# A change to a kernel

A Trainium2 kernel in raw Bass. Each change is traced through the code before it is run; then its result is given, and at the end why.

## The inputs

From the reference program:

~~~python
kernel_name = 'mk_gps_d1_gnn_r32_6e814c'
~~~

The reference program's inputs, by name, type and shape:

~~~text
x: float32 [3125, 256]
src: int32 [50000]
dst: int32 [50000]
L0_gnn_W: float32 [8, 256, 256]
L0_gnn_att_src: float32 [8, 256]
L0_gnn_att_dst: float32 [8, 256]
L0_gnn_bias_gat: float32 [8, 256]
L0_gnn_gate_weights: float32 [8]
L0_gnn_ln_gamma: float32 [256]
L0_gnn_ln_beta: float32 [256]
L0_gnn_Wo: float32 [256, 256]
L0_gnn_bo: float32 [256]
L0_mix_w_norm1: float32 [256]
L0_mix_w_qkv: float32 [256, 768]
L0_mix_w_out: float32 [256, 256]
L0_mix_b_out: float32 [256]
L0_mix_w_norm2: float32 [256]
L0_ffn_gate_w: float32 [256, 16]
L0_ffn_gate_b: float32 [16]
L0_ffn_w1: float32 [16, 256, 512]
L0_ffn_b1: float32 [16, 512]
L0_ffn_w2: float32 [16, 512, 256]
L0_ffn_b2: float32 [16, 256]
L0_ffn_gamma: float32 [256]
L0_ffn_beta: float32 [256]
~~~

## The kernel

This version passes the check below. Parts that the changes do not touch are left out, as marked.

~~~python
from contextlib import ExitStack
import concourse.bass as bass
from concourse import mybir
P = 128
N, D, H = 3125, 256, 8
KD = D // P
NT = -(-N // P)
NP = NT * P
LAST = N - (NT - 1) * P
NE = 50000
CHUNKS = -(-NE // P)
DW = P // H
WINDOWS = -(-N // DW)
STEPS = CHUNKS + WINDOWS - 1
G, HG = 16, 8
GROUPS = -(-STEPS // G)
SJ = -(-(GROUPS * G) // P)
SP_ = SJ * P
ONE, AS = D, D + 1
# ... lines 20 to 27 left out
HD = D // QH
E, F, FK = 16, 512, 512 // P
# ... lines 30 to 38 left out
AX = mybir.AxisListType
ds = bass.ds
class Count:
    def __init__(self, sem, n=1, base=0):
        self.sem, self.n, self.base = sem, n, base
# ... lines 44 to 49 left out
def wait(eng, count, t, k=None):
    v = count.at(t, k)
    if not isinstance(v, int) or v > 0:
        eng.wait_ge(count.sem, v)
# ... lines 54 to 74 left out
def tile(T, t, lo, hi):
    return T[:, t, lo:hi] if isinstance(t, int) else T[:, ds(t, 1), lo:hi].rearrange("p t f -> p (t f)")
# ... lines 77 to 82 left out
class Line:
    def __init__(self, sem):
        self.sem, self.n = sem, 0
# ... lines 86 to 88 left out
    def do(self, ins):
        ins.then_inc(self.sem, 1)
        self.n += 1
        self.eng.wait_ge(self.sem, self.n)
class Loads:
    def __init__(self, sem):
        self.sem, self.n = sem, 0
    def expect(self, n):
        self.n += n
    def wait(self, eng, but=0):
        eng.wait_ge(self.sem, 16 * (self.n - but))
def build(nc, a, out):
    with ExitStack() as top:
        def dram(name, shape, dt=F32):
            return nc.dram_tensor(name, shape, dt, kind="Internal").ap()
        def sb(name, shape, dt=F32, ctx=top):
            return ctx.enter_context(nc.sbuf_tensor(name, shape, dt))
        def ps(ctx, name, shape=(P, 512)):
            return ctx.enter_context(nc.psum_tensor(name, list(shape), F32))
        def sem(name):
            return top.enter_context(nc.semaphore(name))
# ... lines 110 to 114 left out
        cst = sb("cst", [P, 4 * P + 16 + SJ + 2 * NT + 1 + HG * H + 2 * E + 2 * P + G + 1])
        ident, tri, ones, same_win = (cst[:, i * P:(i + 1) * P] for i in range(4))
        o = 4 * P
        iota16, step_no = cst[:, o:o + 16], cst[:, o + 16:o + 16 + SJ]
        o += 16 + SJ
# ... lines 120 to 140 left out
        gw = sb("gw", [P, H], ctx=node_ctx)
        WoT = sb("WoT", [P, KD, D], ctx=node_ctx)
        gwb = sb("gwb", [P, D], ctx=node_ctx)
        bob = sb("bob", [P, D], ctx=node_ctx)
        ms = sb("ms", [P, NT], ctx=node_ctx)
        v_chain = Line(sem("v_chain"))
        consts = Loads(sem("consts_loaded"))
        moves = Loads(sem("sp_moved"))
        s_gate = sem("s_gate")
        edge_ctx = ExitStack()
        srcT = sb("srcT", [P, CHUNKS], U32, edge_ctx)
        step_tab = sb("step_tab", [1, SP_ // G, TAB], I32, edge_ctx)
        free_at = sb("free_at", [1, CHUNKS], I32, edge_ctx)
        step_chunk = dram("step_chunk", (2, SP_), I32)
        stepT = sb("stepT", [P, 4, SP_], ctx=edge_ctx)
        dlocT, lastT, keepT, joinT = (stepT[:, i, :] for i in range(4))
# ... lines 157 to 162 stand in the diff
            ends = sb("ends", [1, 3, C1], ctx=ctx)
            junk = sb("junk", [P, C1], ctx=ctx)
            may_go = sb("may_go", [1, CHUNKS], ctx=ctx)
            cs = sb("cs", [P, 6, SJ], ctx=ctx)
            cnt = sb("cnt", [P, 2], ctx=ctx)
            place_of = sb("place_of", [P, 2], ctx=ctx)
            by_tile = sb("by_tile", [P, 2, NT], ctx=ctx)
            gsd = sb("gsd", [P, SJ, P + 2], I32, ctx)
            turns = sb("turns", [P, SJ, P + 1], ctx=ctx)
            flags = sb("flags", [P, SJ, P + 1], ctx=ctx)
            sc = sb("sc", [P, 4, SJ], ctx=ctx)
            flagged = sem("flagged")
            tab = sb("tab", [P, SJ, 3, P], ctx=ctx)
# ... lines 176 to 185 left out
            gmx = sb("gmx", [P, 2], ctx=ctx)
# ... lines 187 to 192 left out
            xT = sb("xT", [P, 2, KD, P], ctx=ctx)
            ez = sb("ez", [P, 2, 2 * D], ctx=ctx)
            mz = sb("mz", [P, 2, 2 * D], ctx=ctx)
            qk = sb("qk", [P, 2, 2 * D], ctx=ctx)
            vv = sb("vv", [P, 2, KD, P + 1], ctx=ctx)
            pT = [ps(ctx, f"pT{c}") for c in range(2)]
            pQ = [ps(ctx, f"pQ{c}") for c in range(2)]
# ... lines 200 to 207 stand in the diff
            pj = [pT[0], pT[1], pQ[0], pQ[1], pV[0]]
            pw4 = [pQ[0], pQ[1], pV[0], pV[1]]
            ones_in, v_W, v_gw, v_stat = sem("ones_in"), sem("v_W"), sem("v_gw"), sem("v_stat")
            a_gw, a_rs = sem("a_gw"), sem("a_rs")
            normed, copied, xT_ps, xT_sb = (Count(sem(n)) for n in ("normed", "copied", "xT_ps", "xT_sb"))
            qkv_ps, elu_e, v_sb = Count(sem("qkv_ps")), Count(sem("elu_e")), Count(sem("v_sb"), 2)
            qk_sb, a_sb, kv_done = Count(sem("qk_sb"), 2), Count(sem("a_sb"), 2), Count(sem("kv_done"))
            qT_ps, qT_sb = Count(sem("qT_ps")), Count(sem("qT_sb"))
            with nc.Block() as block:
                @block.sync
                def _(sp):
                    sp.dma_start(cst[:, :], a["cst"][:, :]).then_inc(consts.sem, 16)
                    sp.dma_start(end_i[:, :], a["chunk_end"][:, :]).then_inc(consts.sem, 16)
                    sp.dma_start(ends[:, 2, :], a["chunk_no"][:, :]).then_inc(consts.sem, 16)
                    sp.dma_start(srcT[:, :], a["src_T"][:, :]).then_inc(consts.sem, 16)
                    consts.wait(sp)
                    for k in range(KD):
                        sp.dma_start(W[:, k, :, :], a["W"][:, k * P:(k + 1) * P, :].rearrange("h p d -> p h d")).then_inc(s_W, 16)
# ... lines 226 to 231 stand in the diff
                        sp.sem_inc(s_gate, 1)
                        wait(sp, copied, t)
                        sp.sem_inc(s_gate, 1)
                        sp.dma_start(row(node_rows, t), tile(xna, t, 0, RW)).then_inc(moves.sem, 16)
                    def store_flags(t, c, r):
                        if isinstance(t, int) and 7 <= t < 7 + SJ:
                            j = t - 7
# ... lines 239 to 243 left out
                    moves.expect(NT + 1 + SJ)
                    moves.wait(sp)
                @block.gpsimd
                def _(pool):
# ... lines 248 to 250 left out
                    for j in range(SJ):
                        pool.indirect_dma_start(gsd[:, j, :], None, a["dst_chunk"][:, :], at_row(rowc[:, 0, j:j + 1])).then_inc(s_gsd, 16)
                    pool.wait_ge(s_gsd, 16 * SJ)
                    with nc.allow_non_contiguous_dma(reason="a word of each step"):
                        pool.dma_start(step_chunk[0, :].rearrange("(p j) -> p j", j=SJ), rowc[:, 0, :].bitcast(I32)).then_inc(s_chunk_row, 16)
                        pool.dma_start(step_chunk[1, :].rearrange("(p j) -> p j", j=SJ), gsd[:, :, P + 1]).then_inc(s_chunk_row, 16)
# ... lines 257 to 259 left out
                def _(act):
                    consts.wait(act)
# ... lines 262 to 264 left out
                    act.dma_start(gw[:, :], a["gate_weights"].partition_broadcast(P)).then_inc(s_wq, 16)
# ... lines 266 to 289 left out
                    def vs(t, c, r):
                        wait(act, kv_done, t - 2)
                        act.sem_inc(s_gate, 1)
                        for g in range(KD):
                            act.activation(vv[:, c, g, 0:P], pV[c][:, g * P:(g + 1) * P], ACT.Copy, scale=col(rr, t)).then_inc(v_sb.sem, 1)
                    act.wait_ge(v_gw, 1)
                    act.activation(gw[:, :], gw[:, :], ACT.Exp, bias=gmx[:, 0:1], accum_out=gmx[:, 1:2]).then_inc(a_gw, 1)
                    act.wait_ge(v_stat, NT + 3)
                    def qTs(t, c, r):
                        wait(act, qT_ps, t)
                        act.activation(qT[:, :, t * P:(t + 1) * P] if isinstance(t, int) else qT[:, :, ds(t * P, P)],
                                       pq[:, 0:D].rearrange("p (k f) -> p k f", k=KD), ACT.Copy).then_inc(qT_sb.sem, 1)
                    pipeline(act, NT, [(3, qTs), (0, copies), (1, exps), (1, vs)])
                @block.tensor
                def _(pe):
                    consts.wait(pe)
                    pe.wait_ge(end_ready, 1)
                    pe.matmul(pE[:, 0:C1], ones[0:1, :], ends[:, 1, :], start=True, stop=True).then_inc(ends_ps, 1)
                    pe.matmul(pW[:, 0:C1], ones[0:1, :], ends[:, 0, :], start=True, stop=True).then_inc(ends_ps, 1)
# ... lines 309 to 322 left out
                    for j in range(2 * H):
                        k, h = j // H, j % H
                        pe.wait_ge(a_wq, j // 2 + 1)
                        for d in range(KD):
                            mm = pe.matmul(pq[:, 2 * j:2 * j + 2], WT[:, k, h, d, :], attT[:, d, h, :], start=(d == 0), stop=(d == KD - 1))
# ... lines 328 to 336 left out
                    def qkv(t, c, r):
# ... lines 338 to 344 left out
                        for k in range(KD):
                            pe.matmul(pV[c][:, 0:D], xT[:, c, k, :], wq[:, k, 2 * D:3 * D], start=(k == 0), stop=(k == KD - 1))
                        for k in range(KD):
                            mm = pe.matmul(pV[c][:, D:D + 2 * H], xT[:, c, k, :], V[:, k, :], start=(k == 0), stop=(k == KD - 1))
                        mm.then_inc(qkv_ps.sem, 1)
                    def kv(t, c, r):
# ... lines 351 to 353 left out
                        m = LAST if last else P
                        for g in range(KD):
                            mm = pe.matmul(pK[:, g, :], qk[0:m, c, D + g * P:D + (g + 1) * P], vv[0:m, c, g, :],
                                           start=first and g == 0, stop=last, skip_group_check=True)
                        mm.then_inc(kv_done.sem, 1)
                        wait(pe, qT_sb, t - 1)
                        for k in range(KD):
# ... lines 361 to 366 stand in the diff
                        for i, plane in enumerate((tab[:, j, 0, :], turns[:, j, 1:P + 1], tab[:, j, 1, :], tab[:, j, 2, :])):
                            mm = pe.transpose(pj[j][:, i * P:(i + 1) * P], plane, ident)
                        mm.then_inc(tabs_ps, 1)
                @block.vector
                def _(dve):
                    line = v_chain.on(dve)
                    dve.memset(eps[:, 0:1], LN_EPS)
                    dve.memset(eps[:, 1:2], RMS_EPS)
                    dve.memset(eps[:, 2:3], 0.0)
                    line.do(dve.memset(vv[:, :, :, P:P + 1], 1.0))
                    consts.wait(dve)
                    line.do(dve.tensor_scalar(end_i[:, :], end_i[:, :], 4, None, ALU.arith_shift_right))
                    line.do(dve.tensor_scalar(ends[:, 0, :], end_i[:, :], -1.0, float(WINDOWS - 1), ALU.mult, ALU.add))
# ... lines 380 to 382 left out
                    for j in range(SJ):
# ... lines 384 to 405 left out
                    for j in range(5):
                        dve.wait_ge(s_x[j], 16)
# ... lines 408 to 419 left out
                    line.do(dve.reciprocal(rs[:, :], rs[:, :]))
# ... lines 421 to 423 left out
                    dve.reciprocal(rr[:, :], rr[:, :]).then_inc(v_stat, 1)
                    dve.wait_ge(v_stat, NT + 3)
                    dve.wait_ge(s_wq, 48)
                    line.do(dve.tensor_reduce(gmx[:, 0:1], gw[:, :], AX.X, ALU.max))
                    dve.tensor_scalar(gmx[:, 0:1], gmx[:, 0:1], -1.0, None, ALU.mult).then_inc(v_gw, 1)
                    dve.wait_ge(steps_ps, 2)
                    dve.tensor_copy(V[:, :, :].rearrange("p k (i h) -> p k h i", i=2), pq[:, 0:4 * H].rearrange("p (k h i) -> p k h i", h=H, i=2)).then_inc(v_W, 1)
# ... lines 431 to 434 left out
                    def elu(t, c, r):
# ... lines 436 to 442 left out
                        dve.tensor_scalar(tile(xna, t, AS, AS + H), pV[c][:, D:D + H], 0.0, None, ALU.add).then_inc(a_sb.sem, 1)
                        dve.tensor_scalar(tile(ad, t, 0, H), pV[c][:, D + H:D + 2 * H], 0.0, None, ALU.add).then_inc(a_sb.sem, 1)
                    def flag_turns():
                        dve.wait_ge(s_gsd, 16 * SJ)
                        dve.memset(turns[:, :, P:P + 1], 1.0)
                        line.do(dve.tensor_tensor(turns[:, :, 0:P], gsd[:, :, 1:P + 1], gsd[:, :, 0:P], ALU.not_equal))
                    def flag_values():
                        dve.tensor_scalar(flags[:, :, :], turns[:, :, :], -BIG, None, ALU.mult).then_inc(flagged, 1)
                        line.do(dve.tensor_tensor(sc[:, 0, :], gsd[:, :, 1], cs[:, 3, :], ALU.subtract))
                    def step_codes():
# ... lines 453 to 455 left out
                    def step_joins():
# ... lines 457 to 459 left out
                    def step_planes(j):
                        def part():
                            dve.tensor_scalar(tab[:, j, 0, :], gsd[:, j, 1:P + 1], cs[:, 3, j:j + 1], None, ALU.subtract)
                            dve.tensor_scalar(tab[:, j, 1, :], ones, sc[:, 2, j:j + 1], None, ALU.mult)
                            dve.tensor_scalar(tab[:, j, 2, :], ones, sc[:, 3, j:j + 1], None, ALU.mult).then_inc(tabs, 1)
                        return part
                    def chunk_part(i, lo, hi):
                        def part():
                            dve.wait_ge(s_chunk_row, 48)
                            by_step = chunk_row[:, i, :].rearrange("o (q s j) -> o j q s", s=G, j=SJ)
                            for j in range(lo, hi):
                                g = slice(j * P // G, (j + 1) * P // G)
                                if i == 0:
                                    line.do(dve.tensor_scalar(step_tab[:, g, G], by_step[:, j, :, G - 1], 1.0, None, ALU.add))
# ... lines 474 to 488 stand in the diff
                        for b in range(P // HD):
                            s = slice(b * HD, (b + 1) * HD)
                            dve.tensor_copy(kvd[s, g, b * HD:(b + 1) * HD], pK[s, g, b * HD:(b + 1) * HD])
                            dve.tensor_copy(kvd[s, g, P + b:P + b + 1], pK[s, g, P:P + 1])
                    for j in range(SJ):
                        dve.wait_ge(tabs_ps, j + 1)
                        s = slice(j * P, (j + 1) * P)
                        line.do(dve.tensor_copy(stepT[:, :, s], pj[j][:, :].rearrange("p (i n) -> p i n", i=4)))
                    line.do(dve.tensor_scalar(firstT[:, :], keepT, slot_code, None, ALU.is_equal))
                    line.do(dve.scalar_tensor_tensor(out=keepT, in0=keepT, scalar=2.0 * DW, in1=firstT[:, :], op0=ALU.is_ge, op1=ALU.subtract))
        md_rows = dram("md_rows", (SP_ * DW, 2 * H))
        ad_step = dram("ad_step", (SP_, P))
        MW = HG * (H + 1)
        top_rows = dram("top_rows", (GROUPS * G, DW * MW + H + 1))
        with ExitStack() as ctx:
            gad = sb("gad", [P, SJ, P], ctx=ctx)
            adsd = sb("adsd", [P, SP_ // HG, H], ctx=ctx)
            s_gad = sem("s_gad")
            moves.expect(2)
# ... lines 508 to 517 left out
            after = sb("after", [P, P], ctx=ctx)
# ... lines 519 to 521 left out
            pick1 = sb("pick1", [P, G], ctx=ctx)
            car = sb("car", [P, V2, 1], ctx=ctx)
            shr = sb("shr", [P, V2, 2], ctx=ctx)
            shm = sb("shm", [P, V2, G], ctx=ctx)
            rsc = sb("rsc", [P, V2, G], ctx=ctx)
            pexp = sb("pexp", [P, V2, G, H], ctx=ctx)
            topl = sb("topl", [P, V2, G, H + 1], ctx=ctx)
            topd = sb("topd", [P, V2, 2, MW], ctx=ctx)
# ... lines 530 to 536 stand in the diff
            mm_ = sb("mm", [P, SJ, P], ctx=ctx)
            resetT = sb("resetT", [P, SP_], ctx=ctx)
            mall = flat[:, 0:SP_]
            mdT = flat[:, SP_:3 * SP_].rearrange("p (j d i h) -> p j d i h", d=DW, i=2, h=H)
            pM, pS, pC = ps(ctx, "pM"), ps(ctx, "pS"), ps(ctx, "pC")
            pO = [ps(ctx, f"pO{i}") for i in range(PB)]
            eq_ps, z_ps_ = pM[:, 0:2 * P], pM[:, 2 * P:3 * P]
            ex_ps, tl_ps, td_ps = pS[:, 0:P], pS[:, P:2 * P], pS[:, 2 * P:2 * P + 2 * MW]
# ... lines 545 to 551 stand in the diff
            sq = sb("sq", [P, D], ctx=ctx)
            hx = sb("hx", [P, 2, D], ctx=ctx)
# ... lines 554 to 563 stand in the diff
            fetched, as_in = sem("fetched"), Count(sem("as_in"))
            masks, eqT_ps, eqT_sb = qkv_ps.then(NT, 2), normed.then(NT), copied.then(NT)
            z_ps, z_low, z_sb, stat = elu_e.then(NT), Count(sem("z_low")), v_sb.then(NT), Count(sem("stat"), 9)
            lm_in, chain_ps, share, rs_ps = qk_sb.then(NT), a_sb.then(NT, 2), Count(sem("share"), 2), kv_done.then(NT)
            turned, p_in, tl_in = Count(sem("turned"), 2), Count(sem("p_in")), qT_ps.then(NT)
            td_in_ps, td_in = Count(sem("td_in_ps")), qT_sb.then(NT)
            pw_in, prod, acced, den_in = Count(sem("pw_in"), 2), Count(sem("prod"), G, 1 + AHEAD * G), Count(sem("acced"), G), Count(sem("den_in"))
            md_ps, md_sb = Count(sem("md_ps")), Count(sem("md_sb"))
            UPTO, CHAIN, AFTER, CARRY, TOP, LESS, SCALE, KEEP, LASTS = range(1, 10)
            def groups(stages):
                for tau in range(GROUPS + max(lag for lag, _ in stages)):
# ... lines 575 to 580 stand in the diff
                return T[:, g * G:(g + n) * G]
            def turns_of(k):
                return PARTS * 16 * (k // V3)
            adsd_moves = moves.n
            with nc.Block() as block:
                @block.gpsimd
                def _(pool):
                    for j in range(SJ):
# ... lines 589 to 603 left out
                def _(dve):
# ... lines 605 to 607 left out
                    dve.memset(ml[:, SJ - 1, :, :], 0.0)
                    line.do(dve.memset(co[:, 0:1], -BIG))
                    line.do(dve.memset(acc[:, V3 - 1, HG - 1, :], 0.0))
                    def mask_eq(g):
# ... lines 612 to 614 left out
                    def mask_ad(g):
# ... lines 616 to 637 left out
                    def max_carry(g):
# ... lines 639 to 642 left out
                    def max_top(g):
# ... lines 644 to 646 left out
                    def max_less(g):
                        wait(dve, stat, g, TOP)
                        dve.tensor_scalar(shr[:, g % V2, 0:1], car[:, g % V2, :], top_[:, g % V2, 0:1], 0.0, ALU.subtract, ALU.min).then_inc(stat.sem, 1)
                    def old_scale(g):
# ... lines 651 to 668 left out
                    def accumulate(s):
                        def stage(g):
                            k, n = 2 * g + s // HG, g * G + s
                            if s % HG == 0 and k >= V3:
                                dve.wait_ge(s_agg[k % V3], turns_of(k))
                                wait(dve, den_in, k - V3)
                            wait(dve, prod, g, s + 1)
                            if n:
                                dve.wait_ge(acced.sem, n)
                            if s == 0:
                                wait(dve, stat, g, KEEP)
                            before = acc[:, k % V3, s % HG - 1, 0:D + 1] if s % HG else acc[:, (k - 1) % V3, HG - 1, 0:D + 1]
# ... lines 681 to 700 stand in the diff
                            line.do(dve.tensor_scalar(resetT[:, :], resetT[:, :], -1.0, BIG, ALU.add, ALU.mult))
                    def heads(g):
                        if g == GROUPS - 1:
                            dve.wait_ge(s_top, 16 * (GROUPS + SJ))
                            line.do(dve.tensor_scalar(has[:, :, :], ml[:, :, :, H], -1.0, BIG, ALU.add, ALU.mult))
                            dve.tensor_tensor(mm_[:, :, :].rearrange("p j (d h) -> p j d h", h=H), ml[:, :, :, 0:H], has[:, :, :].unsqueeze(3).to_broadcast([P, SJ, DW, H]),
                                              ALU.add).then_inc(md_sb.sem, 1)
# ... lines 708 to 710 left out
                    def z_sum(t):
# ... lines 712 to 714 left out
                    def z_inverse(t):
                        wait(dve, on_sb, t, 1)
                        dve.reciprocal(rz[:, QH:2 * QH], rz[:, 0:QH]).then_inc(on_sb.sem, 1)
                    @node_tile
                    def divide(t):
                        wait(dve, on_sb, t, 2)
                        for g in range(KD):
                            ins = dve.tensor_tensor(on[:, g * P:(g + 1) * P].rearrange("p (b m) -> p b m", m=HD), z_of[:, g, 0:P].rearrange("p (b m) -> p b m", m=HD),
# ... lines 723 to 729 stand in the diff
                        s = slice(j * 4 * P, min((j + 1) * 4 * P, SP_))
                        before = mall[:, 4 * P - 1:4 * P] if j else -BIG
                        ins = dve.tensor_tensor_scan(mall[:, s], resetT[:, s], (pM, pX)[j][:, 0:s.stop - s.start], before, ALU.add, ALU.max)
                        if j:
                            ins.then_inc(md_sb.sem, 1)
                        else:
                            line.do(ins)
                    for i in (1, 0):
                        wait(dve, md_ps, 2 - i)
                        for j in range(2):
                            n = slice(j * 4, min((j + 1) * 4, SJ))
                            ins = dve.tensor_copy(mdT[:, n, :, i, :], pO[2 - 2 * i + j][:, 0:(n.stop - n.start) * P].rearrange("p (j d h) -> p j d h", d=DW, h=H))
                        ins.then_inc(md_sb.sem, 1)
                @block.scalar
                def _(act):
                    def copy_as(g):
# ... lines 746 to 751 left out
                        for s in range(G):
                            ins = act.activation(asb[:, g % V2, s, :], rows[:, ds(at[s], 1), AS:AS + H].rearrange("p c h -> p (c h)"), ACT.Copy)
                        ins.then_inc(as_in.sem, 1)
# ... lines 755 to 784 left out
                    def keep_den(i):
                        def stage(g):
                            k = 2 * g + i
                            wait(act, acced, g, (i + 1) * HG)
                            act.activation(dall[:, k * HG:(k + 1) * HG], acc[:, k % V3, :, D], ACT.Copy).then_inc(den_in.sem, 1)
# ... lines 790 to 804 left out
                    groups([(1, mean_square), (1, copy_h), (1, fifth), (1, last_flags), (1, last_max), (3, keep_den(0)), (3, keep_den(1)), (1, shrink), (1, exps), (0, copy_eq),
                            (1, copy_top), (0, copy_on), (0, copy_as)])
                @block.tensor
                def _(pe):
                    pe.sem_inc(prod.sem, 1)
                    def eq_turn(g):
# ... lines 811 to 815 left out
                    def scores(g):
# ... lines 817 to 823 left out
                    def last_heads(g):
# ... lines 825 to 827 left out
                    def carries(g):
                        wait(pe, stat, g, CHAIN)
                        pe.matmul(car_ps, same_head[0:H, :], co[:, g * G:g * G + G], start=True, stop=True).then_inc(chain_ps.sem, 1)
                    def turn_back(g):
# ... lines 832 to 847 left out
                    def product(lo, hi):
                        def stage(g):
                            for s in range(lo, hi):
                                n = g * G + s
                                if s % 4 == 0:
                                    at[:] = nc.values_load_multi_w_load_instructions(step_tab[0:1, g, s:s + 4], engines=(mybir.EngineType.PE,), min_val=0, max_val=RING - 1,
                                                                                  skip_runtime_bounds_check_because="a chunk's slot")[1]
                                    if s % HG == 0:
                                        wait(pe, pw_in, g, s // HG + 1)
                                        pe.sem_inc(s_gate, 1)
                                if n >= PB:
                                    pe.wait_ge(acced.sem, n - PB + 1)
                                    pe.sem_inc(s_gate, 1)
                                pe.matmul(pO[n % PB][:, 0:D + 1], pw[:, s // HG, s % HG, :], rows[:, ds(at[s % 4], 1), 0:D + 1].rearrange("p c f -> p (c f)"),
                                          start=True, stop=True).then_inc(prod.sem, 1)
                        return 2, stage
                    consts.wait(pe)
                    @node_tile
                    def num(t):
# ... lines 867 to 875 left out
                        mm.then_inc(onT_ps.sem, 1)
                    @node_tile
                    def out_proj(t):
                        wait(pe, onT_sb, t)
                        for k in range(KD):
                            pe.matmul(pX[:, 0:D], onT[:, k, :], wo[:, k, :], start=(k == 0), stop=False)
                        pe.matmul(pX[:, 0:D], ones[0:1, :], mbo[0:1, :], start=False, stop=False)
# ... lines 883 to 896 stand in the diff
                    wait(pe, eqT_sb, GROUPS - 1)
                    wait(pe, md_sb, 0)
                    for j in range(SJ):
                        mm = pe.transpose((pM, pX)[j // 4][:, j % 4 * P:(j % 4 + 1) * P], mm_[:, j, :], ident)
                    mm.then_inc(md_ps.sem, 1)
                    wait(pe, acced, GROUPS - 1)
                    for i in (1, 0):
                        wait(pe, md_sb, 1 - i) if i == 0 else wait(pe, den_in, 2 * GROUPS - 1)
                        for j in range(SJ):
                            mm = pe.transpose(pO[2 - 2 * i + j // 4][:, j % 4 * P:(j % 4 + 1) * P], (mall, dall)[i][:, j * P:(j + 1) * P], ident)
# ... lines 907 to 919 stand in the diff
                        sp.dma_start(row(mix_rows, t), hx[:, t % 2, :]).then_inc(s_x2[t % 2], 16)
                    sp.wait_ge(s_gad, 16 * SJ)
                    sp.dma_start(ad_step.rearrange("(j p) n -> p j n", p=P), gad[:, :, :]).then_inc(moves.sem, 16)
                    moves.wait(sp, 1)
                    sp.dma_start(adsd[:, :, :], ad_step.rearrange("(g s) (d h) -> (s d) g h", s=HG, h=H)).then_inc(moves.sem, 16)
                    def load_flags(g):
                        wait(sp, stat, g - V2, TOP)
                        sp.dma_start(flg[:, g % V2, :], flag_rows[g * G * H:(g + 1) * G * H, :]).then_inc(s_flg[g % V2], 16)
                    def store(i):
                        def stage(g):
                            k = 2 * g + i
                            for q in range(PARTS):
                                wait(sp, acced, g, i * HG + (q + 1) * HP)
                                sp.dma_start(agg_rows[k * HG + q * HP:k * HG + (q + 1) * HP, :, :].rearrange("s p f -> p s f"),
                                             acc[:, k % V3, q * HP:(q + 1) * HP, 0:D]).then_inc(s_agg[k % V3], 16)
# ... lines 935 to 940 left out
                    def load_tops(g):
                        if g == GROUPS - 1:
                            sp.wait_ge(s_top, 16 * GROUPS)
                            for j in range(SJ):
                                n = min(P, GROUPS * G - j * P)
                                sp.dma_start(ml[0:n, j, :, :], tops[j * P:j * P + n, :, :]).then_inc(s_top, 16)
                    groups([(0, load_flags), (2, load_tops), (1, store_x2), (2, store(0)), (1, store_top), (2, store(1))])
# ... lines 948 to 950 left out
                    moves.expect(1)
# ... lines 952 to 955 left out
        edge_ctx.close()
# ... lines 957 to 959 left out
        with ExitStack() as ctx:
# ... lines 961 to 964 left out
            consts.expect(1)
# ... lines 966 to 970 left out
            AG = sb("AG", [P, 2, H, D], ctx=ctx)
# ... lines 972 to 981 left out
            both = sb("both", [P, 2, E], ctx=ctx)
# ... lines 983 to 993 left out
            consts.expect(3 + KD)
# ... lines 995 to 1008 left out
            with nc.Block() as block:
                @block.sync
                def _(sp):
                    sp.dma_start(wn2[:, :], a["mix_w_norm2"].partition_broadcast(P)).then_inc(consts.sem, 16)
                    sp.wait_ge(s_mdw, 32)
                    sp.dma_start(md_win.rearrange("(j p d) m -> p j (d m)", p=P, d=DW), mdw[:, :, :]).then_inc(moves.sem, 16)
                    moves.expect(1)
                    moves.wait(sp)
                    sp.dma_start(mdg[:, :, :, :], md_win[0:NP, :].rearrange("(t p) (i h) -> p t i h", p=P, h=H)).then_inc(moves.sem, 16)
                    moves.expect(1)
                    for k in range(KD):
                        sp.dma_start(W[:, k, :, :], a["W"][:, k * P:(k + 1) * P, :].rearrange("h p d -> p h d")).then_inc(consts.sem, 16)
                    sp.dma_start(betb[:, :], a["ffn_beta"].partition_broadcast(P)).then_inc(consts.sem, 16)
                    sp.dma_start(gtw[:, :, :], a["ffn_gate_w"].rearrange("(k p) n -> p k n", p=P)).then_inc(consts.sem, 16)
                    sp.dma_start(gtb[:, :], a["ffn_gate_b"].partition_broadcast(P)).then_inc(consts.sem, 16)
# ... lines 1024 to 1035 left out
                def _(pool):
# ... lines 1037 to 1046 left out
                    def with_bias(t, c, r):
                        wait(pool, r_sum, t - 2)
                        pool.sem_inc(s_gate, 1)
                        pool.tensor_tensor(xg[:, c, :], tile(xna, t, 0, D), gwb[:, :], ALU.add).then_inc(xg_in.sem, 1)
                    def with_x(t, c, r):
                        if isinstance(t, int) and t == 0:
                            consts.wait(pool)
# ... lines 1054 to 1056 left out
                        pool.tensor_tensor(xt[:, c, :], xt[:, c, :], bob[:, :], ALU.add).then_inc(x_sum.sem, 1)
# ... lines 1058 to 1078 left out
                def _(act):
# ... lines 1080 to 1091 left out
                    def own_rows(t, c, r):
# ... lines 1093 to 1095 left out
                        for h in range(H):
                            ins = act.activation(own[:, c, h, :], tile(xna, t, 0, D), ACT.Copy, scale=al[:, 1, t, h:h + 1] if isinstance(t, int) else al[:, 1, ds(t, 1), h:h + 1].rearrange("p t h -> p (t h)"))
                        ins.then_inc(own_in.sem, 1)
# ... lines 1099 to 1132 left out
                def _(pe):
                    consts.wait(pe)
# ... lines 1135 to 1142 left out
                    def weigh(lo, hi):
                        def stage(t, c, r):
                            if lo == 0:
                                wait(pe, r_sum, t - 1)
                            for i in range(lo, hi):
# ... lines 1148 to 1151 left out
                            if hi == 4:
# ... lines 1153 to 1160 left out
                    def project(t, c, r):
                        wait(pe, nT_sb, t)
                        wait(pe, y_sum, t - 1)
                        for k in range(KD):
                            mm = pe.matmul(pG[:, 0:D], nT[:, c, k, :], WoT[:, k, :], start=(k == 0), stop=(k == KD - 1))
# ... lines 1166 to 1173 left out
                    def rank(t, c, r):
# ... lines 1175 to 1178 left out
                        pe.matmul(pY[:, D + 2 * E:D + 3 * E], ones, both[:, c, :], start=True, stop=True).then_inc(rank_ps.sem, 1)
# ... lines 1180 to 1186 left out
                def _(dve):
                    def neighbours(lo, hi):
                        def stage(t, c, r):
                            if lo == 0:
                                dve.wait_ge(s_AG[c], (r + 1) * 16)
                                wait(dve, own_in, t)
                            for h in range(lo, hi):
                                ins = dve.scalar_tensor_tensor(out=own[:, c, h, :], in0=AG[:, c, h, :], scalar=al[:, 0, t, h:h + 1] if isinstance(t, int) else al[:, 0, ds(t, 1), h:h + 1].rearrange("p t h -> p (t h)"),
                                                               in1=own[:, c, h, :], op0=ALU.mult, op1=ALU.add)
                            if hi == H:
                                ins.then_inc(agg_in.sem, 1)
# ... lines 1198 to 1225 left out
                    def inverse(i, counts):
                        def stage(t, c, r):
                            wait(dve, counts[2], t)
                            dve.reciprocal(st[:, c, i, 7:8], st[:, c, i, 7:8]).then_inc(counts[3].sem, 1)
# ... lines 1230 to 1243 left out
                    def top(i):
                        def stage(t, c, r):
# ... lines 1246 to 1252 left out
                            if step == 0:
                                ins = dve.tensor_reduce(value(k), lgt[:, c, k, :], AX.X, ALU.max)
                            elif step == 1:
                                ins = dve.scalar_tensor_tensor(out=tk[:, c, 0, :], in0=lgt[:, c, k, :], scalar=value(k), in1=from_end, op0=ALU.is_equal, op1=ALU.mult)
                            elif step == 2:
                                ins = dve.tensor_reduce(last[:, c, k:k + 1], tk[:, c, 0, :], AX.X, ALU.max)
                            elif step == 3:
                                ins = dve.tensor_scalar(one_hot(k), from_end, last[:, c, k:k + 1], None, ALU.is_equal)
                            elif k == 0:
                                ins = dve.scalar_tensor_tensor(out=lgt[:, c, 1, :], in0=one_hot(0), scalar=-3e38, in1=lgt[:, c, 0, :], op0=ALU.mult, op1=ALU.add)
                            else:
                                wait(dve, rank_ps, t - 1)
                                ins = dve.tensor_tensor(both[:, c, :], one_hot(0), one_hot(1), ALU.add)
                            ins.then_inc(picked.sem, 1)
                        return stage
                    def place(i):
                        def stage(t, c, r):
                            wait(dve, placed, t, i)
                            if i == 0:
                                wait(dve, rank_ps, t)
                                wait(dve, placed, t - 1)
                                ins = dve.tensor_tensor(tk[:, c, 1, :], pY[:, D + E:D + 2 * E], used[:, :], ALU.add)
                            elif i == 1:
                                ins = dve.tensor_tensor(used[:, :], pY[:, D + 2 * E:D + 3 * E], used[:, :], ALU.add)
                            elif i == 2:
                                ins = dve.tensor_tensor(prod2[:, c, :, :], tk[:, c, 1, :].unsqueeze(1).to_broadcast([P, 2, E]),
                                                        pick[:, c, 0:2 * E].rearrange("p (k e) -> p k e", k=2), ALU.mult)
                            elif i == 3:
                                ins = dve.tensor_reduce(pick[:, c, 2 * E:2 * E + 2], prod2[:, c, :, :], AX.X, ALU.add)
                            else:
                                if not isinstance(r, int) or r > 0:
                                    dve.wait_ge(s_scat[c], r * 32)
                                ins = dve.tensor_scalar(slot_x[:, c, :], pick[:, c, 2 * E:2 * E + 2], 0.0, None, ALU.add)
                            ins.then_inc(placed.sem, 1)
# ... lines 1287 to 1290 left out
                    dve.reciprocal(ms[:, :], ms[:, :]).then_inc(scale_in, 1)
# ... lines 1292 to 1300 left out
                    line.do(dve.reciprocal(es[:, 1, :, :], es[:, 0, :, :]))
                    line.do(dve.tensor_tensor(es[:, 1, :, :], es[:, 1, :, :], gw[:, :].unsqueeze(1).to_broadcast([P, NT, H]), ALU.mult))
# ... lines 1303 to 1328 left out
        with ExitStack() as ctx:
# ... lines 1330 to 1338 left out
            consts.expect(2)
            b2_in = sem("b2_in")
            moves.expect(E - len(range(2, E, 3)))
# ... lines 1342 to 1348 left out
            with nc.Block() as block:
                @block.sync
                def _(sp):
                    sp.dma_start(jn[:, :], a["tile_no"][:, :]).then_inc(consts.sem, 16)
                    sp.dma_start(b1[:, :, :], a["ffn_b1"][:, :, :]).then_inc(consts.sem, 16)
                    load_weights(sp, 0)
                    clear(sp, 0)
                    sp.dma_start(b2[:, :, :], a["ffn_b2"].partition_broadcast(P)).then_inc(b2_in, 16)
# ... lines 1357 to 1363 left out
                def _(dve):
# ... lines 1365 to 1371 left out
                    line.do(dve.tensor_tensor_scan(te[:, 1, :], ones[:, 0:E], te[:, 0, :], 0.0, ALU.mult, ALU.add))
# ... lines 1373 to 1375 left out
                    consts.wait(dve)
# ... lines 1377 to 1392 left out
                    line.do(dve.reciprocal(wts[:, 0, :], m[:, 1, :]))
# ... lines 1394 to 1399 left out
        with ExitStack() as ctx:
# ... lines 1401 to 1431 left out
            consts.expect(1)
# ... lines 1433 to 1437 left out
            with nc.Block() as block:
                @block.sync
                def _(sp):
# ... lines 1441 to 1451 left out
                    sp.dma_start(gb[:, :], a["ffn_gamma"].partition_broadcast(P)).then_inc(consts.sem, 16)
# ... lines 1453 to 1462 left out
                def _(act):
# ... lines 1464 to 1467 left out
                    def relu(j, c, r):
# ... lines 1469 to 1472 left out
                        for f in range(FK):
                            ins = act.activation(hT[:, c % 2, f, :], pH[c % 2][:, f * P:(f + 1) * P], ACT.Relu,
                                                 bias=b1[:, ds(e, 1), f:f + 1].rearrange("p e f -> p (e f)"))
                        ins.then_inc(he_sb.sem, 1)
# ... lines 1477 to 1507 left out
                def _(dve):
# ... lines 1509 to 1528 left out
                    consts.wait(dve)
# ... lines 1530 to 1546 left out
                    def inverse(t, c, r):
                        wait(dve, v_sd, t)
                        dve.reciprocal(sf[:, c, 7:8], sf[:, c, 7:8]).then_inc(v_inv.sem, 1)
# ... lines 1550 to 1574 left out
def constants():
# ... lines 1576 to 1581 left out
    parts = [np.eye(P), p[:, None] < p[None, :], np.ones((P, P)), same_window, np.tile(np.arange(16), (P, 1)),
             p[:, None] + P * np.arange(SJ)[None, :], window_in_tile, (p % DW)[:, None], same_step,
             np.tile(E - np.arange(E), (P, 1)), np.tile(PART * np.arange(E), (P, 1)),
             -np.eye(P), p[:, None] % H == p[None, :] % H, p[:, None] // H == np.arange(G)[None, :], (p // H + 1 + 2 * DW)[:, None]]
    return np.concatenate([np.asarray(x, np.float32) for x in parts], axis=1)
def lay_out(inputs):
# ... lines 1588 to 1600 left out
    for k in ("mix_w_norm1", "ln_gamma", "ln_beta"):
# ... lines 1602 to 1605 left out
    a["WoT"] = a.pop("Wo").T
# ... lines 1607 to 1618 left out
~~~

## The check

Each version is built for the chip and then run in the instruction-level simulator with its race detector on. The run must end, and the outputs must be finite and agree with the reference within bounds. A version can fail by a data race, a semaphore race, a deadlock, NaN or inf, wrong values, a read of memory that it has not written, or a refusal by the build. The simulator fills memory that was never written with NaN and refuses most reads of bytes that still belong to an earlier tile. The race detector takes semaphore waits and drains, with what follows from them, as order. Queue order serves between TensorE's matmuls and transposes, except in the row-tile case below; on another engine it does not order a compute instruction's write after an earlier compute instruction's read, whatever the distance. It also counts as data races, when nothing orders them, two engines on one PSUM bank and 32-partition quadrant, reads included; two matmuls from different row tiles of one tiling mode into one bank and quadrant; and two Pool instructions in which different Q7 cores both read or both write the same 16 partitions, the cores being counted from each operand's start partition. A wait on an engine's compute instruction covers its earlier compute instructions. Most reads of SBUF or PSUM bytes last written under another tensor's name are refused, padding included.

## Change 1, to the kernel above

~~~diff
--- before.py
+++ after.py
@@ -157,6 +157,7 @@
         firstT = sb("firstT", [P, SP_], ctx=edge_ctx)
         flag_rows = dram("flag_rows", (SP_ * H, P + 1))
         rowc = sb("rowc", [P, 2, SJ], U32, edge_ctx)
+        wo, mbo = sb("wo", [P, KD, D], ctx=edge_ctx), sb("mix_bo", [1, D], ctx=edge_ctx)
         with ExitStack() as ctx:
             C1 = CHUNKS - 1
             end_i = sb("end_i", [1, C1], I32, ctx)
@@ -200,8 +201,13 @@
             pV = [ps(ctx, f"pV{c}") for c in range(2)]
             pq = ps(ctx, "pq")
             pK = ps(ctx, "pK")[:, 0:KD * (P + 1)].rearrange("p (g n) -> p g n", g=KD)
+            bg = sb("bg", [P, H, D], ctx=ctx)
+            gam = sb("gam", [P, 2, KD], ctx=ctx)
+            betaR = sb("betaR", [P, KD, P], ctx=ctx)
+            v_cw, cw_ps = sem("v_cw"), sem("cw_ps")
             s_W, s_att, s_wq = sem("s_W"), sem("s_att"), sem("s_wq")
             consts.expect(4)
+            BIASES = 7
             WT_ps, a_wq = sem("WT_ps"), sem("a_wq")
             s_x = [sem(f"s_x{j}") for j in range(5)]
             pE, pW = pT[0], pT[1]
@@ -226,6 +232,14 @@
                     for j in range(5):
                         sp.dma_start(xna[:, 5 * j:5 * j + 5, 0:D],
                                      a["x"][5 * j * P:(5 * j + 5) * P, :].rearrange("(t p) f -> p t f", p=P)).then_inc(s_x[j], 16)
+                    sp.wait_ge(s_x[4], 16)
+                    sp.dma_start(bg[:, :, :], a["bias_gat"].partition_broadcast(P)).then_inc(consts.sem, 16)
+                    sp.dma_start(WoT[:, :, :], a["WoT"].rearrange("(k p) n -> p k n", p=P)).then_inc(consts.sem, 16)
+                    sp.dma_start(gam[:, 0, :], a["ln_gamma"][:, :]).then_inc(consts.sem, 16)
+                    sp.dma_start(gam[:, 1, :], a["ln_beta"][:, :]).then_inc(consts.sem, 16)
+                    sp.dma_start(bob[:, :], a["bo"].partition_broadcast(P)).then_inc(consts.sem, 16)
+                    sp.dma_start(wo[:, :, :], a["mix_w_out"].rearrange("(k p) n -> p k n", p=P)).then_inc(consts.sem, 16)
+                    sp.dma_start(mbo[:, :], a["mix_b_out"].partition_broadcast(1)).then_inc(consts.sem, 16)
                     sp.wait_ge(ones_in, 1)
                     def store(t, c, r):
                         wait(sp, a_sb, t)
@@ -361,6 +375,10 @@
                             mm = pe.transpose(pq[:, k * P:(k + 1) * P], qk[:, c, k * P:(k + 1) * P], ident)
                         mm.then_inc(qT_ps.sem, 1)
                     pipeline(pe, NT, [(3, kv), (0, xTs), (1, qkv)])
+                    pe.wait_ge(v_cw, 1)
+                    for k in range(KD):
+                        mm = pe.matmul(pq[:, D:2 * D], betaR[:, k, :], WoT[:, k, :], start=(k == 0), stop=(k == KD - 1))
+                    mm.then_inc(cw_ps, 1)
                     wait(pe, a_sb, NT - 1)
                     for j in range(SJ):
                         pe.wait_ge(tabs, j + 1)
@@ -474,15 +492,34 @@
                                 else:
                                     line.do(dve.tensor_copy(step_tab[:, g, 0:G], by_step[:, j, :, :]))
                         return part
-                    parts = [flag_turns, flag_values, step_codes, step_joins, *(step_planes(j) for j in range(SJ)), chunk_part(0, 0, SJ), chunk_part(1, 0, 3), chunk_part(1, 3, SJ)]
+                    def beta_rows():
+                        consts.wait(dve, -BIASES)
+                        for k in range(KD):
+                            ins = dve.tensor_scalar(betaR[:, k, :], ones, gam[:, 1, k:k + 1], None, ALU.mult)
+                        ins.then_inc(v_cw, 1)
+                    def bias_out():
+                        dve.wait_ge(cw_ps, 1)
+                        dve.tensor_tensor(bob[:, :], bob[:, :], pq[:, D:2 * D], ALU.add)
+                        for k in range(KD):
+                            dve.tensor_scalar(WoT[:, k, :], WoT[:, k, :], gam[:, 0, k:k + 1], None, ALU.mult)
+                    def gate_weights():
+                        dve.wait_ge(a_gw, 1)
+                        line.do(dve.reciprocal(gmx[:, 1:2], gmx[:, 1:2]))
+                        line.do(dve.tensor_scalar(gw[:, :], gw[:, :], gmx[:, 1:2], None, ALU.mult))
+                        line.do(dve.tensor_scalar(gwb[:, :], bg[:, 0, :], gw[:, 0:1], None, ALU.mult))
+                    def gated_bias(lo, hi):
+                        def part():
+                            for h in range(lo, hi):
+                                line.do(dve.scalar_tensor_tensor(out=gwb[:, :], in0=bg[:, h, :], scalar=gw[:, h:h + 1], in1=gwb[:, :], op0=ALU.mult, op1=ALU.add))
+                        return part
+                    parts = [flag_turns, flag_values, step_codes, step_joins, *(step_planes(j) for j in range(SJ)), chunk_part(0, 0, SJ), chunk_part(1, 0, 3), chunk_part(1, 3, SJ),
+                             beta_rows, gate_weights, gated_bias(1, 4), gated_bias(4, H)]
                     FIRST = 3
                     def tables(t, c, r):
                         if isinstance(t, int) and FIRST <= t < FIRST + len(parts):
                             parts[t - FIRST]()
                     pipeline(dve, NT, [(0, norm), (2, elu), (0, tables)], extra=FIRST + len(parts) - 2)
-                    dve.wait_ge(a_gw, 1)
-                    line.do(dve.reciprocal(gmx[:, 1:2], gmx[:, 1:2]))
-                    line.do(dve.tensor_scalar(gw[:, :], gw[:, :], gmx[:, 1:2], None, ALU.mult))
+                    bias_out()
                     wait(dve, kv_done, NT - 1)
                     line.do(dve.memset(kvd[:, :, :], 0.0))
                     for g in range(KD):
@@ -530,7 +567,6 @@
             pw = sb("pw", [P, 2, HG, P], ctx=ctx)
             acc = sb("acc", [P, V3, HG, D + 2], ctx=ctx)
             dall = sb("dall", [P, SP_], ctx=ctx)
-            bg = acc[:, :, :, :].rearrange("p v s f -> p (v s f)")[:, 0:H * D].rearrange("p (h f) -> p h f", h=H)
             flat = rows[:, :, :].rearrange("p r f -> p (r f)")
             ml = sb("ml", [P, SJ, DW, H + 1], ctx=ctx)
             has = sb("has", [P, SJ, DW], ctx=ctx)
@@ -545,7 +581,6 @@
             rs_ps_, last_ps, car_ps = (pC[:, i * G:(i + 1) * G] for i in range(3))
             pX = ps(ctx, "pMix")
             mix_rows = dram("mix_rows", (NP, D))
-            wo, mbo = sb("wo", [P, KD, D], ctx=ctx), sb("mix_bo", [1, D], ctx=ctx)
             rz = sb("rz", [P, 2 * QH], ctx=ctx)
             on = sb("on", [P, D], ctx=ctx)
             onT = sb("onT", [P, KD, P], ctx=ctx)
@@ -554,10 +589,6 @@
             s_x2 = [sem(f"s_x2{c}") for c in range(2)]
             num_ps, on_sb, onT_ps, onT_sb, h_ps = Count(sem("num_ps")), Count(sem("on_sb"), 3), Count(sem("onT_ps")), Count(sem("onT_sb")), Count(sem("h_ps"))
             rms, mixed = Count(sem("rms")), Count(sem("mixed"))
-            gam = sb("gam", [P, 2, KD], ctx=ctx)
-            betaR = sb("betaR", [P, KD, P], ctx=ctx)
-            v_cw, cw_ps = sem("v_cw"), sem("cw_ps")
-            consts.expect(7)
             s_rows = [sem(f"s_rows{c}") for c in range(FLY)]
             s_flg, s_top = [sem(f"s_flg{c}") for c in range(V2)], sem("s_top")
             s_agg = [sem(f"s_agg{c}") for c in range(V3)]
@@ -575,6 +606,7 @@
                     for lag, stage in stages:
                         if 0 <= tau - lag < GROUPS:
                             stage(tau - lag)
+            consts.expect(BIASES)
             def node_tile(stage):
                 return lambda t: stage(t) if t < NT else None
             def steps_of(T, g, n=1):
@@ -681,20 +713,6 @@
                             dve.scalar_tensor_tensor(out=acc[:, k % V3, s % HG, 0:D + 1], in0=before, scalar=rsc[:, g % V2, s:s + 1],
                                                      in1=pO[n % PB][:, 0:D + 1], op0=ALU.mult, op1=ALU.add).then_inc(acced.sem, 1)
                         return 2, stage
-                    def bias_parts(g):
-                        if g:
-                            return
-                        consts.wait(dve)
-                        for k in range(KD):
-                            ins = dve.tensor_scalar(betaR[:, k, :], ones, gam[:, 1, k:k + 1], None, ALU.mult)
-                        ins.then_inc(v_cw, 1)
-                        line.do(dve.tensor_scalar(gwb[:, :], bg[:, 0, :], gw[:, 0:1], None, ALU.mult))
-                        for h in range(1, H):
-                            line.do(dve.scalar_tensor_tensor(out=gwb[:, :], in0=bg[:, h, :], scalar=gw[:, h:h + 1], in1=gwb[:, :], op0=ALU.mult, op1=ALU.add))
-                        dve.wait_ge(cw_ps, 1)
-                        dve.tensor_tensor(bob[:, :], bob[:, :], pO[0][:, 0:D], ALU.add).then_inc(v_cw, 1)
-                        for k in range(KD):
-                            dve.tensor_scalar(WoT[:, k, :], WoT[:, k, :], gam[:, 0, k:k + 1], None, ALU.mult)
                     def resets(g):
                         if g == GROUPS - 1:
                             line.do(dve.tensor_tensor(resetT[:, :], keepT, firstT[:, :], ALU.add))
@@ -723,7 +741,7 @@
                                                     rz[:, QH + g * 4:QH + g * 4 + 4].unsqueeze(2).to_broadcast([P, 4, HD]), ALU.mult)
                         ins.then_inc(on_sb.sem, 1)
                     groups([(2, spread(0)), (2, spread(1)), add[0], add[1], (1, leaky), (1, max_upto), add[2], add[3], (1, max_chain), (1, max_after), add[4], add[5],
-                            (1, max_carry), add[6], (1, max_top), (1, max_less), add[7], (0, z_sum), (0, mask_eq), (0, bias_parts), (0, z_inverse), add[8], (0, divide), (0, mask_ad), add[9], (1, old_scale), add[10],
+                            (1, max_carry), add[6], (1, max_top), (1, max_less), add[7], (0, z_sum), (0, mask_eq), (0, z_inverse), add[8], (0, divide), (0, mask_ad), add[9], (1, old_scale), add[10],
                             (1, old_keep), add[11], (1, top_lasts), *add[12:14], (2, resets), (2, heads), *add[14:]])
                     wait(dve, md_ps, 0)
                     for j in range(2):
@@ -883,14 +901,7 @@
                         pe.matmul(pX[:, 0:D], ident, tile(xna, t, 0, D), start=False, stop=True).then_inc(h_ps.sem, 1)
                     def fill(lo, hi):
                         return 0, lambda g: pe.sem_inc(prod.sem, hi - lo) if g < AHEAD else None
-                    def bias_out(g):
-                        if g:
-                            return
-                        pe.wait_ge(v_cw, 1)
-                        for k in range(KD):
-                            mm = pe.matmul(pO[0][:, 0:D], betaR[:, k, :], WoT[:, k, :], start=(k == 0), stop=(k == KD - 1))
-                        mm.then_inc(cw_ps, 1)
-                    groups([(1, out_proj), fill(0, 2), product(0, 2), (1, scores), fill(2, 5), product(2, 5), (1, last_heads), (0, num), fill(5, 7), product(5, 7), (1, carries), fill(7, 9), product(7, 9), (1, turn_back), (0, eq_turn), (0, bias_out),
+                    groups([(1, out_proj), fill(0, 2), product(0, 2), (1, scores), fill(2, 5), product(2, 5), (1, last_heads), (0, num), fill(5, 7), product(5, 7), (1, carries), fill(7, 9), product(7, 9), (1, turn_back), (0, eq_turn),
                             fill(9, 12), product(9, 12), (1, shares), fill(12, 14), product(12, 14), (1, tops), (0, turn), fill(14, 16), product(14, 16)])
                     wait(pe, mixed, NT - 1)
                     wait(pe, z_sb, GROUPS - 1)
@@ -907,13 +918,6 @@
                         mm.then_inc(md_ps.sem, 1)
                 @block.sync
                 def _(sp):
-                    sp.dma_start(bg[:, :, :], a["bias_gat"].partition_broadcast(P)).then_inc(consts.sem, 16)
-                    sp.dma_start(WoT[:, :, :], a["WoT"].rearrange("(k p) n -> p k n", p=P)).then_inc(consts.sem, 16)
-                    sp.dma_start(gam[:, 0, :], a["ln_gamma"][:, :]).then_inc(consts.sem, 16)
-                    sp.dma_start(gam[:, 1, :], a["ln_beta"][:, :]).then_inc(consts.sem, 16)
-                    sp.dma_start(bob[:, :], a["bo"].partition_broadcast(P)).then_inc(consts.sem, 16)
-                    sp.dma_start(wo[:, :, :], a["mix_w_out"].rearrange("(k p) n -> p k n", p=P)).then_inc(consts.sem, 16)
-                    sp.dma_start(mbo[:, :], a["mix_b_out"].partition_broadcast(1)).then_inc(consts.sem, 16)
                     @node_tile
                     def store_x2(t):
                         wait(sp, mixed, t)
~~~

### Trace

1. Hunks in order.
 - Top: `wo` [P,2,256] and `mbo` [1,256] move to `edge_ctx`.
 - First context: new `bg` [P,8,256], `gam`, `betaR` [P,2,128], `v_cw`, `cw_ps`; `BIASES = 7`.
 - Sync, block 1: seven loads on `consts.sem` behind `s_x[4]`.
 - PE, block 1: two matmuls into `pq[:, D:2 * D]` after the pipeline.
 - DVE, block 1: parts `beta_rows`, `gate_weights`, two `gated_bias`; `bias_out` after the pipeline.
 - Block 2: `bg` (a view of `acc`), `wo`, `mbo`, `gam`, `betaR` and the semaphores are removed; `consts.expect(7)` becomes `consts.expect(BIASES)` further down.
 - Block 2 DVE `bias_parts`, PE `bias_out` on `pO[0]` and the seven sync loads are removed, with both list entries.

2. The count on `consts`. `consts.expect(4)` gives n = 4 in block 1. Plain waits there ask for 64. `consts.wait(dve, -BIASES)` computes 16 * (4 + 7) = 176. Sync issues four loads, runs `consts.wait(sp)` (64), and only later issues the seven, so can a late load help to meet a wait for 64? It cannot, since the seven are issued after 64 has been seen. In block 2 n becomes 11, so `consts.wait(pe)` asks for 176, which was reached in block 1. The counts agree.

3. Loads against consumers. `bg`, `gam`, `WoT` and `bob` are all read on DVE after `beta_rows` has waited for 176, and the parts run in list order. PE reads `WoT` after `v_cw` >= 1, which comes from the last `betaR` write on DVE, after that wait. The DMA completions therefore precede the PE read through DVE. `wo` and `mbo` are read in block 2 under the names by which they were loaded. `sp.wait_ge(s_x[4], 16)` waits on a load that sync itself has already issued, so there is no cycle.

4. The part schedule. NE = 50000 gives CHUNKS = 391, WINDOWS = 196, STEPS = 586, GROUPS = 37, SJ = 5, NT = 25. `parts` grows from 4 + 5 + 3 = 12 to 16. With FIRST = 3, `flag_turns` runs at t = 3, `beta_rows` at t = 15, `gate_weights` at 16, and `gated_bias` at 17 and 18. `extra` is 3 + 16 - 2 = 17, where it was 13, so it grows by the same four trips. The body of `pipeline` is left out, but 18 < 25 and the parity of the change is even. `gate_weights` waits for `a_gw`, which ACT raises before its pipeline once `v_gw` is up, and DVE raised `v_gw` before its own pipeline. No cycle appears.

5. The DVE chain. Is `gw` complete before it is a scalar operand? The Trainium skill warns that a scalar operand just written on the same engine is read stale without a semaphore. Each write of `gmx`, `gw` and `gwb` is under `line.do`, which waits for the increment, so every successive read is ordered. In `bias_out` the three writes have no increment, but they touch distinct tensors; `WoT` is overwritten only after `cw_ps` >= 1, which the last matmul raises. The following `line.do(dve.memset(kvd...))` covers them. This chain holds.

6. Operand rules. `betaR[:, k, :]` is [128,128] and `WoT[:, k, :]` is [128,256]; the output is 256 fp32 in one bank, columns 256 to 511. The `tensor_tensor` on `bob` has one PSUM input. Both are legal. SBUF in block 1 grows by 8 KiB for `bg`, 1 KiB for `betaR`, and 3 KiB for `wo` and `mbo`; the full total cannot be formed because of left-out allocations.

7. The bank of `pq`. The new matmuls use the bank in which the q transposes live. The last PE trips of `kv` read:
 `wait(pe, qT_sb, t - 1)`, then `pe.transpose(pq[:, k * P:(k + 1) * P], ...)`, then `mm.then_inc(qT_ps.sem, 1)`.
 First trip t = 0: nothing to wait for, columns 0 to 255 are written, `qT_ps` becomes 1. Middle trip t = 12: PE waits until the ACT copy of t = 11 is done, then writes. Last trip t = 24: it waits for the copy of t = 23 and writes. No PE stage follows, as lag 3 makes `kv` the last stage to run.

8. The reader is ACT: `qTs(24)` does `wait(act, qT_ps, t)` and then reads `pq[:, 0:D]`, raising `qT_sb` at its end. Which line keeps the new matmul away from that read? PE goes on to `pe.wait_ge(v_cw, 1)`. That increment is from DVE at t = 15, long before the end, and says nothing about ACT's trip 24. Next come `pe.matmul(pq[:, D:2 * D], ..., start=(k == 0), ...)`. The next wait, `wait(pe, a_sb, NT - 1)`, stands after the matmuls, and concerns DVE. The left-out lines at the head of `kv` run before the transposes, so they cannot wait for a copy that itself waits for those transposes. The copy of tile 24 and the matmul are unordered.

9. Do disjoint columns excuse it? They do not. The Trainium skill's PSUM page says that two engines on one bank and 32-partition quadrant at the same time collide even at disjoint columns. Both accesses span all 128 partitions of `pq`. Whichever timing falls out, no semaphore joins them, so the detector has a PE write against an ACT read. The old code used `pO[0]` in block 2, before its accumulators were in use.

10. The DVE side of the same bank. `bias_out` waits for `cw_ps`, which orders it behind PE but not behind `qTs(24)`. Its read of `pq[:, D:2 * D]` is thus also unordered with ACT's read, and reads against reads count. The two PE writes themselves, transposes then matmuls, are in order on TensorE. `start` clears only the bits of the bank, so the transposed data stay.

11. The remaining places. Removing `bias_parts` also takes away the second `v_cw` increment and its `cw_ps` wait; no printed wait uses v_cw >= 2. `bg` no longer aliases `acc`, and nothing in block 2 needs it.

12. Weighing. Counts, loads, scalar chain and schedule close. The conflict on the `pq` bank between the matmul after the pipeline and ACT's copy of tile 24 holds on every schedule, because no semaphore path exists, and it is met at the end of block 1, before anything in block 2. An unformed SBUF total is only a weak possibility of refusal. The forecast is a data race.

Verdict before the run: it fails with a data race (chance of passing: 5 in 100).

### Result

The version failed with a data race.

~~~text
PsumBankConflict: PSUM bank conflict (core 0): Activation READ(pq) and the earlier PE WRITE(pq) both use PSUM bank 6, partitions 0-31, and nothing orders them: the earlier instruction is PE instruction #370 and engine Activation is only synchronized with PE instructions through #368.
Prior Instruction I-703 :  PE Matmult out=[dt.float32@pq_set+256:[[512, 128], [1, 256]]] in=[dt.float32@WoT_set+256:[[512, 128], [1, 256]], dt.float32@betaR_set+128:[[256, 128], [1, 128]]] start_tensor_calc=False stop_tensor_calc=True tile_size=(128, 128) tile_position=(0, 0)  update:S[cw_ps]++1
Current Instruction I-431 : ACT Activation wait:S[qT_ps]>=25 out=[dt.float32@qT_y_set+3072:[[6400, 128], [3200, 2], [1, 128]]] in=[dt.float32@pq_set:[[512, 128], [1, 256]], 0, 1, 0] func=ActivationFunctionType.Copy  update:S[qT_sb]++1
~~~

## Trying a fix

Step 8 found this: I-703, PE #370, is the k = 1 matmul, and I-431, waiting for `qT_ps` >= 25, is the copy of tile 24, ordered only through #368. PE must wait for `qT_sb` first; through `cw_ps` that also orders the DVE read of step 10.

~~~diff
--- before.py
+++ after.py
@@ -376,4 +376,5 @@
                         mm.then_inc(qT_ps.sem, 1)
                     pipeline(pe, NT, [(3, kv), (0, xTs), (1, qkv)])
+                    wait(pe, qT_sb, NT - 1)
                     pe.wait_ge(v_cw, 1)
                     for k in range(KD):
~~~

The wait asks for all 25 copies, so both matmuls follow the last ACT read of `pq`, and DVE follows ACT through `cw_ps`. ACT needs only the last transposes, issued before this wait, so no cycle arises and no count changes. What is left is a fault that this one hid: the enlarged SBUF was accepted by the build, but the moved loads and block 2 may not have been fully run. Those risks look small. Chance of passing: 88 in 100.

The patched version passed the check.

The pass confirms the cause. It shows no second fault behind the first: the moved loads, the part schedule and block 2 ran clean together, though no run tested them one by one; the patched version was not run on a chip. The patch cures the fault at its source and changes no count. It gives up the overlap of the two matmuls with ACT's copy of tile 24, which their shared bank forbids anyway.

## Why change 1 failed

The deciding rule is that PSUM accesses of two engines must be ordered by bank and 32-partition quadrant, not by column; the message and the Trainium skill's PSUM page both give it. Before the change no PE write to `pq` followed the last transposes in the first block, and the product went to `pO[0]` in the second block. The result on a chip could be wrong too: the page reports `PSUM_COLLISION` and wrong data in the colliding reads when such accesses overlap. Not run on one.

The trace in hindsight. The forecast was right, with the right cause. Steps 7 to 9 decided it.

Step 5 is false twice. "Each write of `gmx`, `gw` and `gwb` is under `line.do`": the negated maximum carries `.then_inc(v_gw, 1)`, and ACT's Exp writes `gw` and `gmx[:, 1:2]` with `.then_inc(a_gw, 1)`; `dve.wait_ge(a_gw, 1)` orders these. "they touch distinct tensors": the three writes go to `bob` and to two slices of `WoT`.

Step 10 named a second conflict, DVE's read of `pq` against ACT's. The message does not show it; in the patched version the wait for `qT_sb` followed by `cw_ps` orders that pair as well. The SBUF doubt of step 6 was settled by the failing run, since the build had accepted that version. Step 4 rested on the left-out body of `pipeline`, and step 8 reasoned about the left-out head of `kv`.

To carry over. When a matmul is added after a pipeline into spare columns of a PSUM bank, check that the last trip's reader on another engine, if it shares a 32-partition quadrant with the matmul, is ordered before it, by a wait or through a chain of waits; a wait on trip `t - 1` leaves the final copy open, and disjoint columns do not separate the accesses.
